# A change to a kernel

A Trainium2 kernel in raw Bass. Each change is traced through the code before it is run; then its result is given, and at the end why.

## The inputs

From the reference program:

~~~python
kernel_name = 'mk_metaformer_d1_conv_nchw512_r2_c18b30'
~~~

The reference program's inputs, by name, type and shape:

~~~text
x: float32 [8, 256, 32, 32]
L0_conv_qkv_w: float32 [768, 256, 1, 1]
L0_conv_agg_dw_w: float32 [768, 1, 5, 5]
L0_conv_agg_pw_w: float32 [768, 8, 1, 1]
L0_conv_proj_w: float32 [256, 512, 1, 1]
L0_conv_bn_gamma: float32 [256]
L0_conv_bn_beta: float32 [256]
L0_conv_bn_mean: float32 [256]
L0_conv_bn_var: float32 [256]
L0_ffn_router_w: float32 [11, 256]
L0_ffn_W1: float32 [6, 256, 341]
L0_ffn_b1: float32 [6, 341]
L0_ffn_W2: float32 [6, 341, 256]
L0_ffn_b2: float32 [6, 256]
~~~

## The kernel

This version passes the check below. Parts that the changes do not touch are left out, as marked.

~~~python
import numpy as np
from contextlib import ExitStack
import concourse.bass as bass
from concourse import mybir
F32 = mybir.dt.float32
F16 = mybir.dt.float16
U32 = mybir.dt.uint32
ALU = mybir.AluOpType
ACT = mybir.ActivationFunctionType
AX_X = mybir.AxisListType.X
P = 128
B, C, HH, WW = 8, 256, 32, 32
T = HH * WW
CT = C // P
QKV = 3 * C
QT = QKV // P
DIM = 8
TAPS = 5
E, F = 6, 341
FT = (E * F + P - 1) // P
NP_ = 11
CH = 512
NCH = T // CH
TT = T // P
HG = P // DIM
RD = P + HG
WB = 2
GB = 4
LAG = 3
STEP = CH // 2
X_SCALE, W_SCALE, G_SCALE = 256.0, 64.0, 16.0
LN_C_EPS, LN_T_EPS, ATT_EPS, BN_EPS = 1e-6, 1e-5, 1e-15, 1e-5
CENTER = (TAPS // 2) * TAPS + TAPS // 2
LAST_TAP = CENTER + 1
BASE_TAPS = [CENTER + TAPS, CENTER - TAPS, CENTER - 1, CENTER + 2 * TAPS, CENTER - 2 * TAPS, CENTER - 2]
PAIRS = (1, 2, 0)
def base_taps(s, m):
    return (0 if m in (2, 3) else len(BASE_TAPS)) if s == 0 else 3
def tap_order(s, pair):
    skip = BASE_TAPS[:base_taps(s, 2 * pair)] + [CENTER, LAST_TAP]
    return [CENTER] + [t for t in range(TAPS * TAPS) if t not in skip] + [LAST_TAP, None]
def tap_ops(s):
    return [(pair, tap, m) for pair in PAIRS for tap in tap_order(s, pair) for m in (2 * pair, 2 * pair + 1)]
def schedule():
    o = []
    given = set()
    waiting = []
    stream = [(s, f) for s in range(B) for f in range(NCH * FT)]
    todo = list(stream)
    unsplit = []
    def give(*items, n=1):
        for it in items:
            o.append(it)
            given.add(it)
            if it[0] in BANKED and n > 1:
                base(n)
    def base(n):
        o.extend(waiting[:n])
        del waiting[:n]
    def rest():
        base(len(waiting))
    def add_base(s, a):
        waiting.extend(("base", s, m, i) for m in (a, a + 1) for i in range(base_taps(s, m)))
    def second(k):
        s, n = stream[k]
        give(("second", s, n))
        if n % FT == FT - 1:
            give(("final", s, n // FT))
    def fill(k):
        for _ in range(k):
            if todo and ("low", todo[0][0], 1, CT - 1) in given and (("exp", todo[0][0]) in given or todo[0][1] < 2):
                i = len(stream) - len(todo)
                give(("ffn",) + todo.pop(0))
                while unsplit and ("exp", unsplit[0][0]) in given:
                    give(("gsplit",) + unsplit.pop(0))
                unsplit.append(stream[i])
                if i >= LAG:
                    second(i - LAG)
            base(1)
    def left(s):
        return sum(it[0] == s for it in todo)
    def qkv(s, m):
        return [("qkv", s, m, ch) for ch in range(NCH)]
    def agg(s, m):
        return [("agg", s, m, ch) for ch in range(NCH)]
    def norm_in(s):
        return [[("squares", s, 0, 0)], [("squares", s, 0, 1), ("sums", s, 0)],
                [], [("stats", s, 0), ("rnorm", s, 0)], [],
                [("rbc", s, 0, 0), ("rbc", s, 0, 1)], [("apply", s, 0, 0)], [("apply", s, 0, 1)]]
    def norm_out(s):
        return [[("high", s, 0, 0)], [("low", s, 0, 0), ("high", s, 0, 1)], [("low", s, 0, 1)]]
    give(("squares", 0, 0, 0), ("squares", 0, 0, 1), ("sums", 0, 0), ("weights", 0), ("stats", 0, 0), ("rnorm", 0, 0), ("rbc", 0, 0, 0), ("rbc", 0, 0, 1), ("apply", 0, 0, 0),
         ("apply", 0, 0, 1), ("weights", 1), ("high", 0, 0, 0), ("low", 0, 0, 0), ("high", 0, 0, 1), ("low", 0, 0, 1))
    give(*[it for m in range(2, QT) for it in qkv(0, m)])
    add_base(0, 2)
    add_base(0, 4)
    for j in range(B + 1):
        d, c, a, f = j < B, j >= 1, j + 1 < B, j + 2 < B
        new, nxt = j - 1, j + 1
        n = 3 if j == 0 else 1
        if c:
            give(*agg(new, 0), *agg(new, 1))
            fill(1)
            for t in range(TT):
                give(("att", new, 1, t))
                if t == 3:
                    fill(1)
                    give(("scale", new, 1, 0))
            give(("scale", new, 1, 1))
        if j == 0:
            for group in norm_in(1)[:2]:
                give(*group)
        if d:
            give(*qkv(j, 0), *qkv(j, 1), n=n)
            add_base(j, 0)
            if j == 0:
                for group in norm_in(1)[2:]:
                    give(*group, n=n)
        out = norm_out(nxt) if a else [[], [], []]
        toks = [("tok", j, t) for t in range(TT)] if d else []
        if c:
            fill(2)
            give(*[("back", new, 1, ch, g) for ch in range(NCH) for g in range(2)])
            fill(1)
            give(("proj", new, 0, 0), *out[0], *toks[:2])
            give(("proj", new, 0, 1), *toks[2:4])
            give(("proj", new, 1, 0), *out[1], *toks[4:6])
            give(("proj", new, 1, 1), *toks[6:])
        else:
            give(*out[0], *out[1])
        if c:
            give(*out[2])
            fill(1 if d else 2)
            give(("squares", new, 1, 0), ("squares", new, 1, 1), ("sums", new, 1))
        else:
            give(*out[2], *toks, n=n)
        if d:
            give(("relu_q", j, 0))
            give(("kv", j, 0, 0), ("kv", j, 0, 1), n=n)
            give(("mask", j, 0), ("relu_q", j, 1))
        if c:
            fill(1)
            give(("stats", new, 1), ("rnorm", new, 1))
            fill(1)
        if d:
            give(*[("att", j, 0, t) for t in range(4)], n=n)
        if c:
            fill(1 if d else 2)
            give(("rbc", new, 1, 0), ("rbc", new, 1, 1), ("apply", new, 1, 0), ("apply", new, 1, 1))
        if d:
            give(("scale", j, 0, 0))
            give(*[("att", j, 0, t) for t in range(4, TT)], n=n)
        if c:
            give(("high", new, 1, 0))
            fill(1 if d else 2)
            give(("high", new, 1, 1))
        if d:
            give(("scale", j, 0, 1))
        if c:
            give(("low", new, 1, 0), ("low", new, 1, 1))
            if a:
                give(*qkv(nxt, 2))
            give(("logits", new))
        if d:
            give(*[("back", j, 0, ch, g) for ch in range(NCH) for g in range(2)], n=n)
        if c:
            if a:
                give(*qkv(nxt, 3))
            else:
                fill(1)
            fill(left(new - 1) + 2)
            give(("exp", new))
        rest() if j == 0 else None
        if d:
            give(*agg(j, 2), *agg(j, 3))
            if a and c:
                add_base(nxt, 2)
        if j == 0:
            give(*qkv(1, 2), *qkv(1, 3))
            add_base(1, 2)
        if d:
            for group in norm_in(j + 2) if f else [[]] * 4:
                give(*group)
                fill(1)
            fill(1)
            give(*agg(j, 4))
            fill(1)
            give(*agg(j, 5))
            fill(1)
            if a:
                for m in (4, 5):
                    for it in qkv(nxt, m):
                        give(it)
                        fill(1)
                add_base(nxt, 4)
            else:
                fill(4)
            give(("kv", j, 1, 0))
            fill(2)
            give(("kv", j, 1, 1))
            fill(1)
            give(("mask", j, 1))
            while left(new) > KEEP and new >= 0:
                fill(1)
            if j == 0:
                rest()
    k = len(stream)
    fill(k)
    rest()
    give(("gsplit",) + stream[-1])
    for i in range(k - LAG, k):
        second(i)
    return o
KEEP = 9
BANKED = ("qkv", "agg", "kv", "stats", "rbc", "att", "back", "proj", "tok", "logits", "ffn")
ORDER = schedule()
FILL = {it: n for n, it in enumerate([it for it in ORDER if it[0] in BANKED])}
BASE_NO = {it[1:]: n + 1 for n, it in enumerate([it for it in ORDER if it[0] == "base"])}
def taps_before(s, pair):
    done = sum(len(tap_ops(i)) for i in range(s))
    return done + sum(2 * len(tap_order(s, p)) for p in PAIRS[:PAIRS.index(pair)])
def taps_done(s, pair):
    return taps_before(s, pair) + 2 * len(tap_order(s, pair))
def norm_before():
    runs = [(it[1], it[2]) for it in ORDER if it[0] == "squares" and it[3] == 0]
    return dict(zip(runs[1:], runs))
def sum_b_before():
    users, prev, table = {}, {}, {}
    for it in ORDER:
        if it[0] == "proj":
            prev, slots = dict(users), [it[3]]
        elif it[0] == "final":
            prev, slots = dict(users), range(CT)
        else:
            continue
        for m in slots:
            table[it[:2] + (it[2], m, it[0])] = prev.get(m)
            users[m] = (it[0], it[1], it[2])
    return table
NORM_BEFORE = norm_before()
SUM_B_BEFORE = sum_b_before()
def build(nc, x, w_qkv, w_dw, w_pw, w_proj, bn, bn_rows, w_router, w1, b1, w2, b2, parts, out):
    with ExitStack() as ctx:
        def sb(name, shape, dt=F32):
            return ctx.enter_context(nc.sbuf_tensor(name, shape, dt))
        def sem(name):
            return ctx.enter_context(nc.semaphore(name))
# ... lines 248 to 281 left out
        sum_b = sb("sum_b", [P, 2, CH])
        hb = sb("hb", [P, GB, CH])
        gh, gl = (sb(n, [P, GB, CH], F16) for n in ("gh", "gl"))
        st = [sb(f"st{i}", [P, 2, TT]) for i in range(2)]
        sv = [sb(f"sv{i}", [P, 4, TT]) for i in range(2)]
# ... lines 287 to 304 left out
        dacc = ctx.enter_context(nc.psum_tensor("dacc", [P, 2, T], F32))
        acc = ctx.enter_context(nc.psum_tensor("acc", [P, CT, CH], F32))
        wbk = [ctx.enter_context(nc.psum_tensor(f"wbk{i}", [P, CH], F32)) for i in range(WB)]
# ... lines 308 to 329 left out
        bank_drained = sem("bank_drained")
# ... lines 331 to 347 left out
        g_high = sem("g_high")
        g_scaled = sem("g_scaled")
        g_low = sem("g_low")
        summed_up = sem("summed_up")
        acc_drained = sem("acc_drained")
        out_made = sem("out_made")
# ... lines 354 to 356 left out
        NB = CT * NCH
        ROUTE = 13
        block = ctx.enter_context(nc.Block())
        def drained(it):
            return FILL[it] + 1
        def clip(tap):
            dy, dx = tap // TAPS - TAPS // 2, tap % TAPS - TAPS // 2
            oy, iy, ny = max(0, -dy), max(0, dy), HH - abs(dy)
            ox, ix, nx = max(0, -dx), max(0, dx), WW - abs(dx)
            return (slice(oy, oy + ny), slice(ox, ox + nx)), (slice(iy, iy + ny), slice(ix, ix + nx))
        @block.sync
        def _(sp):
# ... lines 369 to 376 left out
            for i in range(2):
                sp.dma_start(w2r[i], w2.rearrange("(i t p) n -> i p t n", p=P, i=2)[i]).then_inc(w2_loaded, 16)
            sp.dma_start(dww[:], w_dw.rearrange("(k p) n -> p k n", p=P)).then_inc(w_loaded, 16)
            for g in range(HG):
                sp.dma_start(pw[g * DIM:(g + 1) * DIM, :, :], w_pw.rearrange("i (m n) -> i m n", m=QT)
                             ).then_inc(w_loaded, 16)
            sp.dma_start(b2s[:], b2.rearrange("(k p) n -> p k n", p=P)).then_inc(w_loaded, 16)
            sp.dma_start(b1s[:], b1).then_inc(w_loaded, 16)
            sp.dma_start(pws[:], parts.rearrange("p (t n) -> p t n", n=NP_)).then_inc(w_loaded, 16)
            sp.wait_ge(weights_ready, 1)
            for i in range(2):
                sp.dma_start(yrs[i][:], x[i].rearrange("(k p) n -> p k n", p=P)).then_inc(yr_loaded, 16)
            for it in ORDER:
                if it[0] == "apply" and it[2:] == (0, CT - 1) and it[1] + 1 < B:
                    s = it[1]
                    sp.wait_ge(normed[0], s * 2 + 2)
                    sp.dma_start(xa[:], x[s + 1].rearrange("(k p) n -> p k n", p=P)).then_inc(x_loaded, 16)
                elif it[0] == "final":
                    s, c = it[1:]
                    yr = yrs[s % 2]
                    sp.wait_ge(out_made, s * NB + (c + 1) * CT)
                    sp.dma_start(out[s, :, c * CH:(c + 1) * CH].rearrange("(k p) n -> p k n", p=P),
                                 yr[:, :, c * CH:(c + 1) * CH]).then_inc(out_stored, 16)
                    if c == NCH - 1 and s + 2 < B:
                        sp.wait_ge(out_stored, (s + 1) * (16 * NCH))
                        sp.dma_start(yr[:], x[s + 2].rearrange("(k p) n -> p k n", p=P)).then_inc(yr_loaded, 16)
            sp.wait_ge(out_stored, B * NCH * 16)
        @block.tensor
        def _(pe):
            pe.wait_ge(wq_loaded, 16)
            pe.wait_ge(mean_made, 1)
            for dst, lo, hi in ((wbk[0][:, :], 0, CH), (wbk[1][:, 0:QKV - CH], CH, QKV)):
                for k in range(CT):
                    last = nc.tensor.matmul(dst, mean_w[:], wqr[:, k, lo:hi], start=(k == 0), stop=(k == CT - 1))
            last.then_inc(q_means, 1)
            pe.wait_ge(w1_loaded, 32)
            af = dacc[:].rearrange("p a (b n) -> p (a b) n", n=CH)
            for n in range(FT * P // CH):
                for k in range(CT):
                    nc.tensor.matmul(af[:, n, :], mean_w[:], w1r[:, k, n * CH:(n + 1) * CH],
                                     start=(k == 0), stop=(k == CT - 1))
            for k in range(CT):
                last = nc.tensor.matmul(acc[:, 0, 0:NP_], mean_w[:], rws[:, k, :], start=(k == 0), stop=(k == CT - 1))
            last.then_inc(w1_means, 1)
            pe.wait_ge(q_centred, 4)
            pe.wait_ge(consts_made, 1)
            def split_product(dst, wh, wl, dh, dl, m, c):
                parts = [(w, d, k) for w, d in ((wh, dh), (wh, dl), (wl, dh)) for k in range(CT)]
                for i, (w, d, k) in enumerate(parts):
                    last = nc.tensor.matmul(dst, w[:, k, m * P:(m + 1) * P], d[:, k, c * CH:(c + 1) * CH],
                                            start=(i == 0), stop=(i == len(parts) - 1))
                return last
            def second(s, f):
                c, t = f // FT, f % FT
                pe.wait_ge(g_low, s * (NCH * FT) + (f + 1))
                for m in range(CT):
                    if t == 0 and s + c > 0:
                        pe.wait_ge(acc_drained, (s * NCH + c - 1) * CT + (m + 1))
                    for i, (w, d) in enumerate(((w2h, gh), (w2h, gl), (w2l, gh))):
                        last = nc.tensor.matmul(acc[:, m, :], w[:, t, m * P:(m + 1) * P], d[:, f % GB, :],
                                                start=(t == 0 and i == 0), stop=(t == FT - 1 and i == 2),
                                                skip_group_check=True)
                if t == FT - 1:
                    last.then_inc(summed_up, 1)
            for it in ORDER:
                what, s = it[:2]
                if what == "second":
                    second(s, it[2])
                    continue
                if what not in BANKED:
                    continue
                n = FILL[it]
                if n >= WB:
                    pe.wait_ge(bank_drained, n - WB + 1)
                b = wbk[n % WB]
                if what == "qkv":
                    m, c = it[2:]
                    if m == 2 and c == 0:
                        pe.wait_ge(low_made[0], s * 2 + 2)
                        if s == 0:
                            pe.wait_ge(q_split, 1)
                    last = split_product(b[:], wqh, wql, xh, xl, m, c)
                elif what == "agg":
                    m, c = it[2:]
                    if m % 2 == 0 and c == 0:
                        if m == 2 and s == 0:
                            pe.wait_ge(weights_ready, 1)
                        pe.wait_ge(taps, taps_done(s, m // 2))
                    if m < 2:
                        last = nc.tensor.matmul(b[:], pw[:, m, :], dwo[:, m, c * CH:(c + 1) * CH],
                                                start=True, stop=True)
                    else:
                        for i in range(CH // P):
                            o = c * CH + i * P
                            last = nc.tensor.matmul(b[:, i * P:(i + 1) * P], dwo[:, m, o:o + P], pw[:, m, :],
                                                    start=True, stop=True)
                elif what == "tok":
                    t = it[2]
                    if t == 0:
                        pe.wait_ge(bank_drained, drained(("qkv", s, 5, NCH - 1)))
                    for i in range(4):
                        last = nc.tensor.transpose(b[:, i * P:(i + 1) * P], qkvs[:, 2 + i, t * P:(t + 1) * P], ident[:])
                elif what == "kv":
                    h, g = it[2:]
                    if g == 0:
                        pe.wait_ge(bank_drained, drained(("agg", s, 5, NCH - 1) if h else ("tok", s, TT - 1)))
                    for t in range(TT):
                        last = nc.tensor.matmul(b[:, 0:P + 1], kt[:, t, g, :], vt[:, t, g, 0:P + 1],
                                                start=(t == 0), stop=(t == TT - 1))
                elif what == "att":
                    h, t = it[2:]
                    if t == 0:
                        pe.wait_ge(kvm_made[h], s * 4 + 4)
                        if h == 0:
                            pe.wait_ge(q_relued, s * 2 + 2)
                        else:
                            pe.wait_ge(bank_drained, drained(("agg", s, 1, NCH - 1)))
                    for g in range(2):
                        last = nc.tensor.matmul(b[:, g * RD:(g + 1) * RD], qr[:, g, t * P:(t + 1) * P],
                                                kvm[:, g, :], start=True, stop=True)
                elif what == "back":
                    h, c, g = it[2:]
                    if g == 0:
                        pe.wait_ge(att_scaled[h], s * 2 + (c + 1))
                    for i in range(CH // P):
                        last = nc.tensor.transpose(b[:, i * P:(i + 1) * P], kt[:, c * (CH // P) + i, g, :], ident[:])
                elif what == "proj":
                    c, m = it[2:]
                    if m == 0:
                        pe.wait_ge(bank_drained, drained(("back", s, 1, c, 1)))
                    for k in range(2 * CT):
                        last = nc.tensor.matmul(b[:], wp[:, k, m * P:(m + 1) * P],
                                                (ac, qr)[k // CT][:, k % CT, c * CH:(c + 1) * CH],
                                                start=(k == 0), stop=(k == 2 * CT - 1))
                elif what == "stats":
                    L = it[2]
                    for q in range(2):
                        pe.wait_ge(summed[L], s * 2 + (q + 1))
                        data = rb[:, :] if q == 0 else nrm[:, 0, :]
                        for t in range(TT):
                            last = nc.tensor.matmul(b[:, q * STEP + t:q * STEP + t + P], data[:, t * P:(t + 1) * P],
                                                    mean_w[:], start=True, stop=True)
                elif what == "rbc":
# ... lines 520 to 522 left out
                    for t in range(c * (CH // P), (c + 1) * (CH // P)):
                        o = (t - c * (CH // P)) * P
                        last = nc.tensor.matmul(b[:, o:o + P], sv[L][:, 3, t:t + 1].to_broadcast([P, P]), spread[:],
                                                start=True, stop=True)
                elif what == "logits":
                    pe.wait_ge(high_made[1], s * 2 + 2)
                    for k in range(CT):
                        last = nc.tensor.matmul(b[:, 0:NP_], us[:, k:k + 1].to_broadcast([P, P]), rws[:, k, :],
                                                start=(k == 0), stop=(k == CT - 1))
                elif what == "ffn":
                    f = it[2]
                    if f == 0:
                        pe.wait_ge(low_made[1], s * 2 + 2)
                    last = split_product(b[:], w1h, w1l, ths[s % 2], tls[s % 2], f % FT, f // FT)
                last.then_inc(bank_filled, 1)
        @block.scalar
        def _(act):
            act.wait_ge(consts_made, 1)
            def sum_b_free(it, m):
                prev = SUM_B_BEFORE[it[:2] + (it[2], m, it[0])]
                if prev:
                    act.wait_ge(y_made if prev[0] == "proj" else out_made, prev[1] * NB + prev[2] * CT + m + 1)
            for it in ORDER:
                what, s = it[:2]
                if what == "weights":
                    if s == 0:
                        act.wait_ge(q_centred, 4)
                        nc.scalar.activation(wqh[:], wqr, ACT.Copy, scale=W_SCALE).then_inc(q_high, 1)
                        act.wait_ge(setup_dve, 2)
                        nc.scalar.activation(bnr[:, 1, :], bnr[:, 1, :], ACT.Sqrt).then_inc(bn_root, 1)
                        nc.scalar.activation(bnc[:, 3, :], bnc[:, 3, :], ACT.Sqrt).then_inc(bn_root, 1)
                    else:
                        act.wait_ge(w1_centred, 4)
                        nc.scalar.activation(w1h[:], w1r, ACT.Copy, scale=W_SCALE).then_inc(w_high, 1)
                        act.wait_ge(w2_loaded, 32)
                        for i in range(2):
                            nc.scalar.activation(w2h[:, i * (FT // 2):(i + 1) * (FT // 2)], w2r[i], ACT.Copy,
                                                 scale=W_SCALE).then_inc(w_high, 1)
                    continue
                if what == "base":
                    m, i = it[2:]
                    x3 = qkvs[:, m, :].rearrange("p (y x) -> p y x", x=WW)
                    w = dww[:, m, BASE_TAPS[i]:BASE_TAPS[i] + 1]
                    if i == 0:
                        if s == 0:
                            act.wait_ge(weights_ready, 1)
                        act.wait_ge(bank_drained, drained(("qkv", s, m, NCH - 1)))
                        (oy, ox), (iy, ix) = clip(BASE_TAPS[0])
                        d3 = dwo[:, m, :].rearrange("p (y x) -> p y x", x=WW)
                        ins = nc.scalar.activation(d3[:, oy, :], x3[:, iy, :], ACT.Copy, scale=w)
                    else:
                        if BASE_NO[s, m, i] > 2:
                            act.wait_ge(tap_added, BASE_NO[s, m, i] - 2)
                        ins = nc.scalar.activation(tapb[:, i % 2, :], qkvs[:, m, :], ACT.Copy, scale=w)
                    ins.then_inc(tap_scaled, 1)
                    continue
                if what == "high":
                    L, m = it[2:]
                    act.wait_ge(normed[L], s * 2 + (m + 1))
                    if L == 0:
                        nc.scalar.activation(xh[:, m, :], nrm[:, m, :], ACT.Copy).then_inc(high_made[0], 1)
                    else:
                        nc.scalar.activation(ths[s % 2][:, m, :], nrm[:, m, :], ACT.Copy,
                                             accum_out=us[:, m:m + 1]).then_inc(high_made[1], 1)
                    continue
                if what == "gsplit":
                    f = it[2]
                    if f == 0:
                        act.wait_ge(route, s * ROUTE + ROUTE)
                    act.wait_ge(bank_drained, drained(("ffn", s, f)))
                    w = ewg[s % 2][:, f % FT:f % FT + 1]
                    nc.scalar.activation(gh[:, f % GB, :], hb[:, f % GB, :], ACT.Copy, scale=w).then_inc(g_high, 1)
                    nc.scalar.activation(hb[:, f % GB, :], hb[:, f % GB, :], ACT.Copy, scale=w).then_inc(g_scaled, 1)
                    continue
                if what == "squares":
                    L, m = it[2:]
                    if m == 0:
                        if L == 0:
                            act.wait_ge(x_loaded, s * 16 + 16)
                        else:
                            act.wait_ge(y_made, s * NB + NB)
                        if (s, L) in NORM_BEFORE:
                            ps, pL = NORM_BEFORE[s, L]
                            act.wait_ge(low_made[pL], ps * 2 + 2)
                    nc.scalar.activation(nrm[:, m, :], (xa, yrs[s % 2])[L][:, m, :], ACT.Square
                                         ).then_inc(squared[L], 1)
                    continue
                if what == "relu_q":
                    g = it[2]
                    act.wait_ge(bank_drained, drained(("qkv", s, g, NCH - 1)))
                    nc.scalar.activation(qr[:, g, :], qkvs[:, g, :], ACT.Relu).then_inc(q_relued, 1)
                    continue
                if what == "exp":
                    act.wait_ge(max_made, s + 1)
                    nc.scalar.activation(ex[:, 0:NP_], lg[:, 0:NP_], ACT.Exp, bias=rt[:, 0:1],
                                         accum_out=rt[:, 1:2]).then_inc(exp_made, 1)
                    nc.scalar.activation(rt[:, 2:4], mx[:, 0:2], ACT.Exp, bias=rt[:, 0:1]).then_inc(exp_made, 1)
                    continue
                if what == "final":
                    c = it[2]
                    act.wait_ge(summed_up, s * NCH + (c + 1))
                    for m in range(CT):
                        sum_b_free(it, m)
                        nc.scalar.activation(sum_b[:, m, :], acc[:, m, :], ACT.Identity,
                                             scale=1.0 / (W_SCALE * G_SCALE),
                                             bias=obs[s % 2][:, m:m + 1]).then_inc(acc_drained, 1)
                    continue
                if what not in BANKED:
                    continue
                n = FILL[it]
                act.wait_ge(bank_filled, n + 1)
                b = wbk[n % WB]
                if what == "qkv":
                    m, c = it[2:]
                    if c == 0 and m % 2 == 0 and s > 0:
                        act.wait_ge(taps, taps_done(s - 1, m // 2))
                        if m == 0:
                            act.wait_ge(q_relued, s * 2)
                    last = nc.scalar.activation(qkvs[:, m, c * CH:(c + 1) * CH], b[:], ACT.Copy,
                                                scale=1.0 / (X_SCALE * W_SCALE))
                elif what == "agg":
                    m, c = it[2:]
                    tl = slice(c * (CH // P), (c + 1) * (CH // P))
                    bt = b[:].rearrange("p (t n) -> p t n", n=P)
                    if m < 2:
                        last = nc.scalar.activation(qr[:, m, c * CH:(c + 1) * CH], b[:], ACT.Relu)
                    elif m < 4:
                        last = nc.scalar.activation(kt[:, tl, m - 2, :], bt, ACT.Relu)
                    else:
                        last = nc.scalar.activation(vt[:, tl, m - 4, 0:P], bt, ACT.Copy)
                elif what == "tok":
                    t = it[2]
                    bt = b[:].rearrange("p (a g n) -> p a g n", a=2, g=2)
                    nc.scalar.activation(kt[:, t, :, :], bt[:, 0], ACT.Relu)
                    last = nc.scalar.activation(vt[:, t, :, 0:P], bt[:, 1], ACT.Copy)
                elif what == "kv":
                    last = nc.scalar.activation(kvr[:, it[3], :], b[:, 0:P + 1], ACT.Copy)
                elif what == "att":
                    t = it[3]
                    bt = b[:, 0:2 * RD].rearrange("p (g n) -> p g n", g=2)
                    nc.scalar.activation(kt[:, t, :, :], bt[:, :, 0:P], ACT.Copy)
                    last = nc.scalar.activation(den[:, t, :, :], bt[:, :, P:RD], ACT.Copy, bias=ATT_EPS)
                elif what == "back":
                    h, c, g = it[2:]
                    last = nc.scalar.activation((ac, qr)[h][:, g, c * CH:(c + 1) * CH], b[:], ACT.Copy)
                elif what == "proj":
                    sum_b_free(it, it[3])
                    last = nc.scalar.activation(sum_b[:, it[3], :], b[:], ACT.Identity, bias=pbias[:, it[3]:it[3] + 1])
                elif what == "stats":
                    bt = b[:].rearrange("p (q n) -> p q n", n=STEP)
                    last = nc.scalar.activation(st[it[2]][:], bt[:, :, 0:TT], ACT.Copy)
                elif what == "rbc":
                    L, c = it[2:]
                    last = nc.scalar.activation(rb[:, c * CH:(c + 1) * CH], b[:], ACT.Copy)
                elif what == "logits":
                    last = nc.scalar.activation(lg[:, 0:NP_], b[:, 0:NP_], ACT.Copy, scale=1.0 / (T * X_SCALE))
                elif what == "ffn":
                    f = it[2]
                    last = nc.scalar.activation(hb[:, f % GB, :], b[:], ACT.Gelu, bias=b1s[:, f % FT:f % FT + 1],
                                                scale=1.0 / (X_SCALE * W_SCALE))
                last.then_inc(bank_drained, 1)
        @block.gpsimd
        def _(pool):
            chain = [0]
            def after(ins):
                chain[0] += 1
                ins.then_inc(setup_pool, 1)
                pool.wait_ge(setup_pool, chain[0])
            nc.gpsimd.memset(mean_w[:], 1.0 / C).then_inc(mean_made, 1)
            after(nc.gpsimd.memset(ident[:], 0.0))
            after(nc.gpsimd.affine_select(out=ident[:], in_=ident[:], compare_op=ALU.not_equal, fill=1.0, base=0,
                                          pattern=[[-1, P]], channel_multiplier=1))
            for tile, w in ((blk[:].rearrange("p (h i) -> p h i", i=DIM), DIM), (hm[:].unsqueeze(2), 1)):
                after(nc.gpsimd.memset(tile, 1.0))
                after(nc.gpsimd.affine_select(out=tile, in_=tile, compare_op=ALU.is_ge, fill=0.0, base=0,
                                              pattern=[[-DIM, HG], [0, w]], channel_multiplier=1))
                after(nc.gpsimd.affine_select(out=tile, in_=tile, compare_op=ALU.is_ge, fill=0.0, base=DIM - 1,
                                              pattern=[[DIM, HG], [0, w]], channel_multiplier=-1))
            after(nc.gpsimd.memset(spread[:], 0.0))
            after(nc.gpsimd.affine_select(out=spread[:], in_=spread[:], compare_op=ALU.not_equal, fill=X_SCALE, base=0,
                                          pattern=[[-1, P]], channel_multiplier=1))
            after(nc.gpsimd.memset(mhalf[:], -0.5))
            after(nc.gpsimd.memset(lg[:], -3.0e38))
            after(nc.gpsimd.memset(vt[:, :, :, P:P + 2], 1.0))
            after(nc.gpsimd.iota(iota11[:], pattern=[[1, NP_]], base=0, channel_multiplier=0,
                                 allow_small_or_imprecise_dtypes=True))
            nc.gpsimd.memset(ex[:], 0.0).then_inc(consts_made, 1)
            def norm_sums(s, L):
                src = (xa, yrs[s % 2])[L]
                if L == 0:
                    pool.wait_ge(x_loaded, s * 16 + 16)
                else:
                    pool.wait_ge(y_made, s * NB + NB)
                nc.gpsimd.tensor_tensor(rb[:, :], src[:, 0, :], src[:, 1, :], ALU.add).then_inc(summed[L], 1)
                pool.wait_ge(squared[L], s * 2 + 2)
                nc.gpsimd.tensor_tensor(nrm[:, 0, :], nrm[:, 0, :], nrm[:, 1, :], ALU.add).then_inc(summed[L], 1)
            def norm_scale(s, L):
                pool.wait_ge(bank_drained, drained(("stats", s, L)))
                m, q = st[L][:, 0, :], st[L][:, 1, :]
                nc.gpsimd.tensor_tensor(sv[L][:, 0, :], m, m, ALU.mult).then_inc(ln_chain[L], 1)
                pool.wait_ge(ln_chain[L], s * 4 + 1)
                nc.gpsimd.tensor_tensor(sv[L][:, 1, :], q, sv[L][:, 0, :], ALU.subtract).then_inc(ln_chain[L], 1)
                pool.wait_ge(ln_chain[L], s * 4 + 2)
                pool.sem_inc(pool_gate, 1)
                nc.gpsimd.tensor_scalar(sv[L][:, 2, :], sv[L][:, 1, :], 1.0, (LN_C_EPS, LN_T_EPS)[L], ALU.mult, ALU.add
                                        ).then_inc(ln_chain[L], 1)
                pool.wait_ge(ln_chain[L], s * 4 + 3)
                nc.gpsimd.tensor_tensor(sv[L][:, 3, :], sv[L][:, 2, :], mhalf[:], ALU.pow).then_inc(ln_chain[L], 1)
            def norm_apply(s, L, m):
                src = (xa, yrs[s % 2])[L]
                pool.wait_ge(bank_drained, drained(("rbc", s, L, NCH - 1)))
                nc.gpsimd.tensor_tensor(nrm[:, m, :], src[:, m, :], rb[:, :], ALU.mult).then_inc(normed[L], 1)
            def lows(s, L, m):
                high, low = ((xh, xl), (ths[s % 2], tls[s % 2]))[L]
                pool.wait_ge(high_made[L], s * 2 + (m + 1))
                nc.gpsimd.tensor_tensor(low[:, m, :], nrm[:, m, :], high[:, m, :], ALU.subtract
                                        ).then_inc(low_made[L], 1)
            def mask_kv(s, h):
                pool.wait_ge(bank_drained, drained(("kv", s, h, 1)))
                pool.sem_inc(pool_gate, 1)
                for g in range(2):
                    nc.gpsimd.tensor_tensor(kvm[:, g, 0:P], kvr[:, g, 0:P], blk[:], ALU.mult).then_inc(kvm_made[h], 1)
                    nc.gpsimd.tensor_scalar(kvm[:, g, P:RD], hm[:], kvr[:, g, P:P + 1], 0.0, ALU.mult, ALU.add
                                            ).then_inc(kvm_made[h], 1)
            def scale_att(s, h, c):
                pool.wait_ge(rden_made[h], s * 2 + (c + 1))
                tl = slice(c * (CH // P), (c + 1) * (CH // P))
                v = kt[:, tl].rearrange("p t g (h i) -> p (t g h) i", i=DIM)
                r = den[:, tl].rearrange("p t g h -> p (t g h)").unsqueeze(2).to_broadcast([P, CH // P * 2 * HG, DIM])
                nc.gpsimd.tensor_tensor(v, v, r, ALU.mult).then_inc(att_scaled[h], 1)
            for it in ORDER:
# ... lines 754 to 756 left out
                elif what == "base":
                    m, i = it[2:]
                    no = BASE_NO[s, m, i]
                    pool.wait_ge(tap_scaled, no)
                    d3 = dwo[:, m, :].rearrange("p (y x) -> p y x", x=WW)
                    if i == 0:
                        pool.sem_inc(pool_gate, 1)
                        ins = nc.gpsimd.memset(d3[:, HH - 1:HH, :], 0.0)
                    else:
                        pool.wait_ge(tap_added, no - 1)
                        (oy, ox), (iy, ix) = clip(BASE_TAPS[i])
                        t3 = tapb[:, i % 2, :].rearrange("p (y x) -> p y x", x=WW)
                        ins = nc.gpsimd.tensor_tensor(d3[:, oy, ox], d3[:, oy, ox], t3[:, iy, ix], ALU.add)
                    ins.then_inc(tap_added, 1)
                elif what == "low":
                    lows(s, *it[2:])
                elif what == "rnorm":
                    norm_scale(s, it[2])
                elif what == "apply":
# ... lines 776 to 793 left out
                elif what == "gsplit":
                    f = it[2]
                    no = s * (NCH * FT) + (f + 1)
                    pool.wait_ge(g_scaled, no)
                    nc.gpsimd.tensor_tensor(gl[:, f % GB, :], hb[:, f % GB, :], gh[:, f % GB, :], ALU.subtract
                                            ).then_inc(g_low, 1)
        @block.vector
        def _(dve):
# ... lines 802 to 844 left out
            def rden_task(s, h, c):
                dve.wait_ge(bank_drained, drained(("att", s, h, (c + 1) * (CH // P) - 1)))
                tl = slice(c * (CH // P), (c + 1) * (CH // P))
                nc.vector.reciprocal(den[:, tl], den[:, tl]).then_inc(rden_made[h], 1)
            def max_task(s):
                dve.wait_ge(bank_drained, drained(("logits", s)))
                dve.sem_inc(dve_gate, 1)
                nc.vector.max(mx[:], lg[:]).then_inc(route, 1)
                dve.wait_ge(route, s * ROUTE + 1)
                dve.sem_inc(dve_gate, 1)
                nc.vector.max_index(ix[:], mx[:], lg[:]).then_inc(route, 1)
                nc.vector.tensor_scalar(rt[:, 0:1], mx[:, 0:1], -1.0, None, ALU.mult).then_inc(max_made, 1)
# ... lines 857 to 890 left out
            def small_task(what, s):
                if what[0] == "rden":
                    rden_task(s, what[1], what[2])
                elif what[0] == "max":
                    max_task(s)
                else:
                    route_task(s)
                    ew_task(s, s % 2)
            OF_LAST = {16: ("rden", 1, 0), 21: ("rden", 1, 1), 76: ("max",), 84: ("route",)}
            OF_THIS = {62: ("rden", 0, 0), 68: ("rden", 0, 1)}
            for s in range(B + 1):
# ... lines 902 to 905 left out
                for n, (pair, tap, m) in enumerate(tap_ops(s)):
                    if n in OF_LAST and s > 0:
                        small_task(OF_LAST[n], s - 1)
                    if n in OF_THIS:
                        small_task(OF_THIS[n], s)
                    no = taps_before(s, PAIRS[0]) + n
                    a3 = dacc[:, m % 2, :].rearrange("p (y x) -> p y x", x=WW)
                    o3 = dwo[:, m, :].rearrange("p (y x) -> p y x", x=WW)
                    i3 = qkvs[:, m, :].rearrange("p (y x) -> p y x", x=WW)
                    if no > 1:
                        dve.wait_ge(taps, no - 1)
                    if tap is None:
                        ins = nc.vector.tensor_copy(o3[:, :, WW - 1:WW], a3[:, :, WW - 1:WW])
                    elif tap == CENTER:
                        w = dww[:, m, tap:tap + 1]
                        if base_taps(s, m):
                            dve.wait_ge(tap_added, BASE_NO[s, m, base_taps(s, m) - 1])
                            ins = nc.vector.scalar_tensor_tensor(out=dacc[:, m % 2, :], in0=qkvs[:, m, :], scalar=w,
                                                                 in1=dwo[:, m, :], op0=ALU.mult, op1=ALU.add)
                        else:
                            dve.wait_ge(bank_drained, drained(("qkv", s, m, NCH - 1)))
                            ins = nc.vector.tensor_scalar(dacc[:, m % 2, :], qkvs[:, m, :], w, None, ALU.mult)
                    else:
                        (oy, ox), (jy, jx) = clip(tap)
                        dst = o3 if tap == LAST_TAP else a3
                        ins = nc.vector.scalar_tensor_tensor(
                            out=dst[:, oy, ox], in0=i3[:, jy, jx], scalar=dww[:, m, tap:tap + 1],
# ... lines 933 to 949 left out
def kernel(x, L0_conv_qkv_w, L0_conv_agg_dw_w, L0_conv_agg_pw_w, L0_conv_proj_w, L0_conv_bn_gamma, L0_conv_bn_beta,
# ... lines 951 to 953 left out
    def by_part(a):
        a = np.asarray(a)
        return a.reshape(C // DIM, 3, DIM, -1).transpose(1, 0, 2, 3).reshape(QKV, -1)
# ... lines 957 to 981 left out
    args = [nc.dram_tensor(n, a.shape, F32, kind="ExternalInput").ap() for n, a in arrays.items()]
    out = nc.dram_tensor("out", (B, C, T), F32, kind="ExternalOutput").ap()
# ... lines 984 to 987 left out
~~~

## The check

Each version is built for the chip and then run in the instruction-level simulator with its race detector on. The run must end, and the outputs must be finite and agree with the reference within bounds. A version can fail by a data race, a semaphore race, a deadlock, NaN or inf, wrong values, a read of memory that it has not written, or a refusal by the build. The simulator fills memory that was never written with NaN and refuses most reads of bytes that still belong to an earlier tile.

## Change 1, to the kernel above

~~~diff
--- before.py
+++ after.py
@@ -26,7 +26,7 @@
 RD = P + HG
 WB = 2
 GB = 4
-LAG = 3
+LAG = 4
 STEP = CH // 2
 X_SCALE, W_SCALE, G_SCALE = 256.0, 64.0, 16.0
 LN_C_EPS, LN_T_EPS, ATT_EPS, BN_EPS = 1e-6, 1e-5, 1e-15, 1e-5
@@ -85,7 +85,7 @@
         return [("agg", s, m, ch) for ch in range(NCH)]
     def norm_in(s):
         return [[("squares", s, 0, 0)], [("squares", s, 0, 1), ("sums", s, 0)],
-                [], [("stats", s, 0), ("rnorm", s, 0)], [],
+                [], [("stats", s, 0), ("rnorm", s, 0)], [], [],
                 [("rbc", s, 0, 0), ("rbc", s, 0, 1)], [("apply", s, 0, 0)], [("apply", s, 0, 1)]]
     def norm_out(s):
         return [[("high", s, 0, 0)], [("low", s, 0, 0), ("high", s, 0, 1)], [("low", s, 0, 1)]]
@@ -103,8 +103,9 @@
             fill(1)
             for t in range(TT):
                 give(("att", new, 1, t))
+                if t in (2, 5):
+                    fill(1)
                 if t == 3:
-                    fill(1)
                     give(("scale", new, 1, 0))
             give(("scale", new, 1, 1))
         if j == 0:
@@ -119,8 +120,10 @@
         out = norm_out(nxt) if a else [[], [], []]
         toks = [("tok", j, t) for t in range(TT)] if d else []
         if c:
-            fill(2)
-            give(*[("back", new, 1, ch, g) for ch in range(NCH) for g in range(2)])
+            fill(1)
+            give(("back", new, 1, 0, 0), ("back", new, 1, 0, 1))
+            fill(1)
+            give(("back", new, 1, 1, 0), ("back", new, 1, 1, 1))
             fill(1)
             give(("proj", new, 0, 0), *out[0], *toks[:2])
             give(("proj", new, 0, 1), *toks[2:4])
@@ -160,10 +163,10 @@
             give(("low", new, 1, 0), ("low", new, 1, 1))
             if a:
                 give(*qkv(nxt, 2))
-            give(("logits", new))
         if d:
             give(*[("back", j, 0, ch, g) for ch in range(NCH) for g in range(2)], n=n)
         if c:
+            give(("logits", new))
             if a:
                 give(*qkv(nxt, 3))
             else:
@@ -179,7 +182,7 @@
             give(*qkv(1, 2), *qkv(1, 3))
             add_base(1, 2)
         if d:
-            for group in norm_in(j + 2) if f else [[]] * 4:
+            for group in norm_in(j + 2) if f else [[]] * 5:
                 give(*group)
                 fill(1)
             fill(1)
@@ -678,6 +681,9 @@
                     last = nc.scalar.activation(lg[:, 0:NP_], b[:, 0:NP_], ACT.Copy, scale=1.0 / (T * X_SCALE))
                 elif what == "ffn":
                     f = it[2]
+                    no = s * (NCH * FT) + f
+                    if no >= GB:
+                        act.wait_ge(g_low, no - GB + 1)
                     last = nc.scalar.activation(hb[:, f % GB, :], b[:], ACT.Gelu, bias=b1s[:, f % FT:f % FT + 1],
                                                 scale=1.0 / (X_SCALE * W_SCALE))
                 last.then_inc(bank_drained, 1)
~~~

### Trace

1. The hunks, in the diff's order:
   - `LAG` 3 → 4: `second(i)` follows ffn `i+4`. Buffers: `gh`, `gl`, `hb`, `acc`; semaphores: `g_low`, `summed_up`.
   - `norm_in` gains an empty group, so one more `fill(1)`. Buffers: `nrm`, `rb`, `xa`.
   - The att loop fills at t = 2 and 5 instead of at 3.
   - The back items of half 1 are split around a fill. Buffers: `kt`, `qr`, banks.
   - `logits` moves behind `back(j, 0)`. Buffers: `us`, `lg`, a bank.
   - The fallback becomes `[[]] * 5`.
   - Scalar waits `g_low >= no - GB + 1` before Gelu writes `hb`.

2. Sizes: `FT` = (2046+127)//128 = 16 and `NCH` = 2, so a sample has 32 ffn items and the stream 256. Since 32 % 4 = 0, `f % GB` equals the global index modulo 4. Slot owners are i and i+4.

3. `hb` under the new wait. Gelu of item i+4 overwrites the slot that Pool's subtract of item i reads. The wait is `g_low >= (i+4) - 4 + 1 = i+1`. Item 4 waits for 1, item 5 for 2, item 255 for 252. Pool increments `g_low` once per item in order, after its read. The Scalar reads and the in-place write of `hb` for item i are also behind `g_low`, through `g_scaled`. `hb` closes on the added wait.

4. Can that wait block for ever? gsplit i is given right after ffn i+1 in the normal case. Items f = 0 and 1 of a sample can precede `exp`; f = 2 cannot, and its fill gives gsplit 0 and 1. So gsplit i stands in ORDER before ffn i+4 in every case. Pool reaches it through earlier items. No cycle comes from this wait.

5. `gh` in the middle of the stream. ACT writes `gh[:, i % 4, :]` at gsplit i; the old reader is TensorE's second(i-4). The fill of item i gives `ffn i, gsplit i-1, second i-4`; the next gives `ffn i+1, gsplit i, second i-3`. Before gsplit i, ACT drains ffn i+1 with `act.wait_ge(bank_filled, n + 1)`. TensorE issues ffn i+1 after second(i-4), and the Trainium skill (TensorE: Matmul & The Clock Gate) states that matmuls start and complete in program order. For i = 100: second(96) is before ffn 101, which ACT has awaited. Ordered. `gl` follows, because Pool waits `g_scaled` for i, incremented by ACT later still.

6. The sample boundary. The fill of f = 0 gives ffn, then gsplit of the previous f = 31, then a second. At f = 2 ACT has drained ffn f=2 before gsplit 0 and 1, whose old readers are the previous sample's seconds 28 and 29. These were given at the fills of f = 0 and 1, before ffn f=2. Ordered.

7. The end of the stream. After j = 8, `fill(k)` empties `todo`. The last trip gives `ffn 255, gsplit 254, second 251`. Then come `rest()`, `give(("gsplit",) + stream[-1])`, and second 252 to 255. Here gsplit 255 has no ffn 256 in front of it. Does anything order its write after second(251)? Slots: 255 % 4 = 3 and 251 % 4 = 3, the same `gh` and `gl` slot.

8. ACT's waits before that write:
   - Gelu 255: `bank_filled` for ffn 255, which TensorE issues before second(251); and `g_low >= 252`, Pool's subtract of 251, which is also a condition for second(251) to start, not a sign that it ended.
   - gsplit 254: `bank_drained` of ffn 254, ACT's own count.
   - gsplit 255: `bank_drained, drained(("ffn", s, f))`, again ACT's own.
   - `f == 0` is false, so there is no `route` wait.

9. Could a `final` or `base` item close it? Item 251 is sample 7, f = 27, t = 11, so no `summed_up` increment follows second(251). The last final comes from second(255), after gsplit 255. The final of chunk 0 of sample 7 came from item 239, at the fill of 243. Base items exist only up to sample 7's convolution and are used up before its agg items, long before. No banked item follows ffn 255. Nothing closes it.

10. Both sides touch the same bytes. TensorE reads `d[:, f % GB, :]` with `gh` (twice per m) and `gl` for f = 27, slot 3. ACT writes `gh[:, 3, :]` for f = 31, and Pool then writes `gl[:, 3, :]` after `g_scaled`, with no TensorE wait either. With the old lag of 3, second(251) came at the fill of 254, before ffn 255, so the `bank_filled` wait covered it; the new lag takes away that one item of margin.

11. Timing may hide it in values: ACT does one Gelu and two gsplit activations before the write, while TensorE needs six matmuls. That is not an ordering, and the race detector looks for ordering.

12. The att, back and logits moves. rden(new,1,0) at tap 16 needs att t = 3, given as before. back(j,0) needs rden(j,0) at taps 62 and 68, before `max` at 76, so logits behind back(j,0) makes no cycle. agg(j,2) needs only the first pair, 46 taps (23 per block, for s > 0). agg(j,4) needs tap 91, behind `route` at 84, whose `exp` is given earlier. The `kt` overwrite by tok comes after the drain of the last back item. `us` is written by high(new,1), before logits, and not again until the next sample.

13. Extra fills move ffn and base items earlier. `fill` keeps the guard on `low(s,1,1)`, and the nine items kept are used up in the next iteration before `exp`. final(s,1) moves from f = 2 to f = 3 of the next sample, still after its `exp` and before proj(s+2); `SUM_B_BEFORE` is recomputed from ORDER. The bodies of route_task and ew_task are left out and carry no weight here.

14. Weighing: `hb` is protected by the added wait, and `gh`/`gl` by the following ffn everywhere except at item 255. There the write to slot 3 and the reads of second(251) have no edge on any schedule. No deadlock or build refusal was found ahead of it. The forecast is a data race between ACT (and Pool) and TensorE at the stream's tail.

Verdict before the run: it fails with a data race (chance of passing: 6 in 100).

### Result

The version failed with a data race.

~~~text
RaceCondition: Single-core race (core 0)
WRITE(gh) without proper synchronization with prior op READ(gh) which is PE instruction #5478, but this WRITE is only synchronized with PE instructions through #5472.
Prior Instruction I-6934 :  PE Matmult out=[dt.float32@acc_set+512:[[1024, 128], [1, 512]]] in=[dt.float16@gh_set+1536:[[2048, 128], [1, 512]], dt.float16@w2l_set+2944:[[4096, 128], [1, 128]]] start_tensor_calc=False stop_tensor_calc=False tile_size=(128, 128) tile_position=(0, 0) 
Current Instruction I-10461 : ACT Activation wait:S[bank_drained]>=824 out=[dt.float16@gh_set+1536:[[2048, 128], [1, 512]]] in=[dt.float32@hb_set+1536:[[2048, 128], [1, 512]], 0, dt.float32@ewg1_set+15:[[22, 128], [1, 1]], 0] func=ActivationFunctionType.Copy  update:S[g_high]++1
~~~

## Trying a fix

Steps 7 to 10 found it. PE #5478 is the last matmul of second(251): `w2l_set+2944` is t = 11, m = 1. ACT is synchronized through #5472, ffn 255's last matmul, six earlier. `gh_set+1536` is slot 3; `bank_drained` >= 824 is ACT's own count.

~~~diff
--- before.py
+++ after.py
@@ -71,10 +71,10 @@
             if todo and ("low", todo[0][0], 1, CT - 1) in given and (("exp", todo[0][0]) in given or todo[0][1] < 2):
                 i = len(stream) - len(todo)
+                if i >= LAG:
+                    second(i - LAG)
                 give(("ffn",) + todo.pop(0))
                 while unsplit and ("exp", unsplit[0][0]) in given:
                     give(("gsplit",) + unsplit.pop(0))
                 unsplit.append(stream[i])
-                if i >= LAG:
-                    second(i - LAG)
             base(1)
     def left(s):
~~~

TensorE now issues second(i-4) before ffn i, so the `bank_filled` wait before Gelu i covers the old readers of slot i % 4, for item 255 too. `gl` follows through `g_scaled`. The new risk is a deadlock: second(i-4) needs gsplit i-4, which the fill of i-3, or at a boundary that of f = 2, already gave. Each final moves only ahead of one ffn. A hidden fault in the other moves or left-out lines remains possible. Chance of passing: 88 in 100.

The patched version passed the check.

The run confirms that the build finishes without a race or deadlock, in the simulator only; the patched version was not run on a chip. The patch cures the fault: second(251) now precedes ffn 255. It moves every second that a fill gives, though only the tail lacked an edge. Each `final` given in a fill moves ahead of the `gsplit` items of that fill as well, not only ahead of one ffn; its `summed_up` wait needs none of them, so this makes no cycle. It keeps `LAG = 4` but gives up the overlap of ffn i ahead of second(i-4); where fills are adjacent, TensorE's order is that of lag 3.

## Why change 1 failed

The deciding rule is that an overwrite has to be ordered after the last read of the same bytes. The message shows the rule broken; the code shows why the edge is missing. With `LAG = 3`, second(251) preceded ffn 255, whose `bank_filled` wait protected the same lines.

A chip would be exposed too: the Trainium skill (Trainium Architecture — The Big Picture) calls unsynchronised access to the same memory a real hazard. ACT's three activations before the write may hide it in time (not run).

The trace in hindsight. Steps 7 to 10 decided it, and they hold. One sample has 103 banked items, so 824 = 8 * 103 confirms step 9's "No banked item follows ffn 255". The gap from #5472 to #5478 matches the six matmuls of step 11.

The patched version keeps the new order of att, back and logits, the extra fills and the `g_low` wait, so the run bears out, for the simulator, the findings of steps 3, 4, 12 and 13 that these parts bring no race or deadlock. No second fault was named. Step 13 gave the left-out route_task and ew_task no weight.

To carry over. When a lag in a software pipeline is raised and buffer reuse is ordered only through a later item's wait, check the last items of the stream, where that later item does not exist.
